# A change to a kernel

A Trainium2 kernel in raw Bass. Each change is traced through the code before it is run; then its result is given, and at the end why.

## The inputs

From the reference program:

~~~python
kernel_name = 'mk_gnn_resnorm_d4_gnn_r8_8b0f88'
~~~

The reference program's inputs, by name, type and shape:

~~~text
x: float32 [12500, 32]
src: int32 [212500]
dst: int32 [212500]
edge_attr_3: float32 [212500, 3]
L0_gnn_W1: float32 [32, 64]
L0_gnn_b1: float32 [64]
L0_gnn_W2: float32 [64, 64]
L0_gnn_b2: float32 [64]
L0_gnn_W3: float32 [64, 64]
L0_gnn_b3: float32 [64]
L0_gnn_W4: float32 [64, 32]
L0_gnn_b4: float32 [32]
L2_gnn_W1: float32 [64, 32, 32]
L2_gnn_R1: float32 [32, 32]
L2_gnn_b1: float32 [32]
L2_gnn_g1: float32 [32]
L2_gnn_be1: float32 [32]
L2_gnn_W2: float32 [64, 32, 32]
L2_gnn_R2: float32 [32, 32]
L2_gnn_b2: float32 [32]
L2_gnn_g2: float32 [32]
L2_gnn_be2: float32 [32]
L2_gnn_W3: float32 [64, 32, 32]
L2_gnn_R3: float32 [32, 32]
L2_gnn_b3: float32 [32]
L2_gnn_g3: float32 [32]
L2_gnn_be3: float32 [32]
L3_gnn_w: float32 [4, 32, 32]
L3_gnn_fc_w: float32 [1, 64]
L3_gnn_fc_b: float32 [1]
L3_gnn_bias: float32 [32]
~~~

## The kernel

This version passes the check below. Parts that the changes do not touch are left out, as marked.

~~~python
from contextlib import ExitStack
import concourse.bass as bass
from concourse import mybir
F32 = mybir.dt.float32
BF16 = mybir.dt.bfloat16
F16 = mybir.dt.float16
I32 = mybir.dt.int32
ALU = mybir.AluOpType
ACT = mybir.ActivationFunctionType
AX = mybir.AxisListType
P = 128
N = 12500
# ... lines 13 to 18 left out
G = 16
TW = 12
GW = 144
SUB = 4
SUBS = G // SUB
AHEAD = 8
BASIS_AT = (0, 2, 4, 6)
ET = 1664
RING = 4
TURNS = ET // (RING * G)
HALVES = RING * TURNS
WIN = P
# ... lines 31 to 36 left out
LINEAR = ["gin1", "gin2", "gcn1", "gcn2"]
LW = 12
DT = 832
DENSE = {"gin1": 416, "gin2": 640, "gcn1": DT, "gcn2": DT}
UNIT = {"gin1": 32, "gin2": 40, "gcn1": 32, "gcn2": 32}
NEAR_TURNS = {"gin1": 13, "gin2": 8, "gcn1": 13, "gcn2": 13}
# ... lines 43 to 46 left out
OCT = 8
HIS = 11
NCH = 9
CODES = NCH * HIS * LW
GROUP = NCH * HIS * LW * OCT
# ... lines 52 to 70 left out
def near_halves(p):
    return (ET - DENSE.get(p, 0)) // G
class Signal:
    WAY = ["close"]
    def __init__(self, sem, plan, lead=0, wide=None):
        self.sem, self.lead = sem, lead
        self.plans = {"close": plan, "wide": plan if wide is None else wide}
        self.bases = {}
        for way, events in self.plans.items():
            n, self.bases[way] = 0, {}
            for phase in events:
                self.bases[way][phase] = n
                n += events[phase]
    @property
    def plan(self):
        return self.plans[self.WAY[0]]
    def events(self, phase):
        return self.plan[phase]
    def done(self, phase, k):
        return k + (self.bases[self.WAY[0]][phase] + self.lead + 1)
def build(nc, x, src_tile, dst_tile, dst_base, half_base, src_row, dst_ext, attr_tile, gW1, gb1, gW2, gb2, gW3, gb3,
          gW4, gb4, sW, sR, sb_, sg, sbe, aw, fc_w, fc_b, abias, out):
    ctx = ExitStack()
    with ctx:
        def sb(name, shape, dt=F32):
            return ctx.enter_context(nc.sbuf_tensor(name, shape, dt))
        def sem(name):
            return ctx.enter_context(nc.semaphore(name))
# ... lines 99 to 108 left out
        ROW["gin2"], ROW["collect"] = HID, L3ROW
        PASSES = ["gin1", "gin2", "gcn1", "gcn2", "sp1", "sp2", "sp3", "collect", "apply"]
        SPLINE = ["sp1", "sp2", "sp3"]
        big = sb("big", [P, SCAL * ET])
        acc = big[:, 0:NP + WIN]
        rowch = big[:, :].rearrange("p (c e) -> p c e", c=SCAL)
        nodes = sb("nodes", [P, SCAL * ET])
        yn = nodes[:, 0:NT * C].rearrange("p (t c) -> p t c", c=C)
        rn = nodes[:, NT * C:2 * NT * C].rearrange("p (t c) -> p t c", c=C)
        tb_at = SCAL * ET - NT * HID
        tb_h = nodes[:, tb_at:tb_at + NT * HID].rearrange("p (t c) -> p t c", c=HID)
        tb = nodes[:, tb_at:tb_at + NT * C].rearrange("p (t c) -> p t c", c=C)
        tb_att = nodes[:, tb_at:tb_at + NT * L3ROW].rearrange("p (t c) -> p t c", c=L3ROW)
        tilech = nodes[:, :].rearrange("p (c t) -> p c t", c=SCAL)
        all_src = nodes[:, (SCAL - 1) * ET:].bitcast(I32)
        all_attr = nodes[:, (SCAL - 4) * ET:(SCAL - 1) * ET]
# ... lines 125 to 131 stand in the diff
        code = xc_flat[:, 0:DT]
        src_lo = xc_flat[:, DT:2 * DT]
        src_i = xc_flat[:, 2 * DT:3 * DT].bitcast(I32)
        low = xc_flat[:, 0:NT * HID // 2].bitcast(BF16).rearrange("p (t c) -> p t c", c=HID)
        staged_counts = nodes[:, 0:GROUP].bitcast(BF16).rearrange("p (s n) -> p s n", s=2)
        code_i = nodes[:, 0:CODES].bitcast(I32)
        src_hi = nodes[:, CODES:CODES + DT]
        x_left = nodes[:, 0:NT * C].rearrange("p (t c) -> p t c", c=C)
        code_at = GROUP
        code_oh = nodes[:, code_at:code_at + 2 * CODES].bitcast(BF16).rearrange("p (s n) -> p s n", s=4)
        code_at += 2 * CODES
        lo_oh = nodes[:, code_at:code_at + SUB * P].bitcast(BF16).rearrange("p (s t n) -> p s t n", s=2, n=P)
        code_at += SUB * P
        code_iota = nodes[:, code_at:code_at + CODES // 2].bitcast(F16)
        def piece(p, r):
            n = UNIT[p] // OCT * (GROUP // NCH)
# ... lines 148 to 190 left out
        oh_near2 = carve(2 * G * LW).rearrange("p (h t j) -> p h t j", h=2, j=LW)
# ... lines 192 to 196 left out
        oh_near1 = carve(2 * G * LW).rearrange("p (h t j) -> p h t j", h=2, j=LW)
# ... lines 198 to 261 left out
        abr = sb("abr", [P, C])
        idx = sb("idx", [P, RING, G], I32)
        car = sb("car", [P, SCAL])
        pen8 = sb("pen8", [P, SCAL])
        carr = sb("carr", [SCAL, P])
        penr = sb("penr", [SCAL, P])
        carry = sb("carry", [SCAL, P + 1])
        init = sb("init", [P, SCAL])
        ps = ctx.enter_context(nc.psum_tensor("ps", [P, 8, 512], F32))
        oh_close = ps[:, 6, 0:2 * G * TW].rearrange("p (h t j) -> p h t j", h=2, j=TW)
        places = ps[:, 7, 0:GW]
        weights = ps[:, 0:HEADS, 0:MOST]
        near_basis = ps[:, 7, 0:2 * G * KS].rearrange("p (h t k) -> p h t k", h=2, k=KS)
        halves, subs = HALVES, HALVES * SUBS
        AGGREGATES = [p for p in PASSES if p != "collect"]
        near_subs = {p: near_halves(p) * SUBS for p in LINEAR}
# ... lines 278 to 287 stand in the diff
        ut_ready = Signal(sem("ut_ready"), {}, lead=2, wide={p: subs for p in SPLINE})
        z_ready = Signal(sem("z_ready"), {}, lead=4, wide={p: 2 * subs for p in SPLINE})
        y_ready = Signal(sem("y_ready"), {}, lead=4 * SUBS, wide={p: 2 * subs for p in SPLINE})
        msg_ready = Signal(sem("msg_ready"), {}, wide={p: 2 * subs for p in SPLINE})
        v_ready = Signal(sem("v_ready"), {p: ET for p in SPLINE}, lead=2 * G, wide={})
        mom_ps = Signal(sem("mom_ps"), {p: ET for p in SPLINE}, lead=8, wide={})
        mom_added = Signal(sem("mom_added"), {p: ET for p in SPLINE}, lead=8, wide={})
        mom_zero = Signal(sem("mom_zero"), {p: halves + 2 for p in SPLINE}, wide={})
        agg_ps = Signal(sem("agg_ps"), {p: halves + 1 for p in SPLINE}, lead=2, wide={})
        agg_added = Signal(sem("agg_added"), {**{p: halves + 1 for p in SPLINE}, "apply": chunked}, lead=2, wide={})
        lo_made = Signal(sem("lo_made"), {"gin1": DT // SUB}, wide={})
        code_made = Signal(sem("code_made"), {"gin1": DT}, wide={})
        built = Signal(sem("built"), {"gin1": DT}, lead=4, wide={})
        evicted = Signal(sem("evicted"), {"gin1": DT}, lead=2, wide={})
        units = {p: DENSE[p] // UNIT[p] for p in UNIT}
        adds = {p: UNIT[p] for p in UNIT}
        piece_used = Signal(sem("piece_used"), {p: units[p] * NCH for p in UNIT}, lead=3, wide={})
        unit_added = Signal(sem("unit_added"), {p: units[p] * adds[p] for p in UNIT}, lead=2 * max(adds.values()), wide={})
# ... lines 306 to 321 left out
        scal_copied = Signal(sem("scal_copied"), {"collect": halves}, lead=RING)
# ... lines 323 to 329 left out
        bas_ready = Signal(sem("bas_ready"), {}, lead=2, wide={"gin1": halves})
# ... lines 331 to 346 left out
        NODE = ["gin1", "gin2", "gcn1", "gcn2", "sp1", "sp2", "sp3", "apply"]
        HIDDEN = ["gin1", "gin2"]
        hid_ps = Signal(sem("hid_ps"), {p: BLOCKS for p in HIDDEN})
        hid_ready = Signal(sem("hid_ready"), {p: BLOCKS for p in HIDDEN}, lead=2)
        fm_ps = Signal(sem("fm_ps"), {"gin1": BLOCKS})
        out_ps = Signal(sem("out_ps"), {p: BLOCKS for p in NODE}, lead=2)
        out_done = Signal(sem("out_done"), {p: BLOCKS for p in NODE}, lead=4)
        fm_done = Signal(sem("fm_done"), {"gin1": BLOCKS}, lead=1)
# ... lines 355 to 357 left out
        turned_ps = Signal(sem("turned_ps"), {p: BLOCKS for p in TURNED}, lead=2)
        turned = Signal(sem("turned"), {p: BLOCKS for p in TURNED}, lead=2)
        proj_ps = Signal(sem("proj_ps"), {p: BLOCKS for p in PROJ}, lead=2)
        proj_done = Signal(sem("proj_done"), {p: BLOCKS for p in PROJ}, lead=2)
# ... lines 362 to 365 left out
        cstaged = Signal(sem("cstaged"), {}, wide={"rows": SCAL, "tiles": HEADS})
        cturn_ps = Signal(sem("cturn_ps"), {}, lead=2, wide={"rows": SCAL, "tiles": HEADS})
        cturned = Signal(sem("cturned"), {}, lead=1, wide={"rows": SCAL, "tiles": HEADS})
        LEADS = {"pe": [sums_ready, ut_ps, z_ready, mom_ps, agg_ps, out_ps, turned_ps, proj_ps, cturn_ps],
                 "dve": [added, u_ready, y_ready, v_ready, mom_added, agg_added, bas_ready, out_done, proj_done,
# ... lines 371 to 373 left out
        def lead_in(eng, name):
            for s in LEADS[name]:
                eng.sem_inc(s.sem, s.lead)
# ... lines 377 to 389 left out
        def ring_uses(p, close, r):
            n = 0
            for q in PASSES[:PASSES.index(p)]:
                ring = ring_of(q, close)
                n += (near_halves(q) if close else halves) // ring if r < ring else 0
# ... lines 395 to 400 left out
        def gin1_subs(o):
            return [divmod(m, SUBS) for m in range(3 * o, 3 * o + 3)]
        def gin1_chunk(o, x, first):
            if first:
                c = 3 * (o - (STEPS - 3)) + x
            elif o == 0:
                c = 0 if x == 1 else NCH
            else:
                c = 2 * o - 1 + x if x < 2 else NCH
            return c if 0 <= c < NCH else None
        def gin1_loads(o, b, first):
            place = {(max(o, 1), 3): [2 * o + 1], (o, 6): [2 * o + 2]}
            if first:
                place = {(4, 3): [0, 1], (5, 3): [2], (5, 6): [3], (6, 0): [4], (6, 3): [5], (6, 6): [6], (7, 0): [7],
                         (7, 3): [8]}
            return [c for c in place.get((o, b), []) if c < NCH]
# ... lines 417 to 424 stand in the diff
            hpt = near_halves(p) // NEAR_TURNS[p]
            steps, left = [], [(j, s) for j in range(hpt) for s in range(SUBS)]
            for c in range(UPT * NCH):
                upto = (c + 1) * hpt * SUBS // (UPT * NCH)
                steps.append((divmod(c, NCH), [left.pop(0) for _ in range(upto - (hpt * SUBS - len(left)))]))
            return hpt, steps
        def hold(eng, name, s, value):
            eng.wait_ge(s, value)
            if name == "pool":
                eng.sem_inc(asked_pool, 1)
        def quarter_landed(eng, name, p, r, s, uses):
            hold(eng, name, quarter_in[r][s], uses * (16 * SUB) + 16 * SUB * TURNS * SPLINE.index(p))
        def half_landed(eng, name, p, r, uses):
            if p in SPLINE:
                for s in range(SUBS):
                    quarter_landed(eng, name, p, r, s, uses)
            else:
                hold(eng, name, gathered[p][r], uses * (16 * G))
        def rows(p, r):
            w = {"gin1": C + 4, "apply": L3ROW}.get(p) or ROW[p]
            return work[:, r * G * w:(r + 1) * G * w].rearrange("p (t c) -> p t c", c=w)
        def one_hot_rows(p):
            return oh if p in SPLINE or p == "apply" else oh_rows
        def acc_rows(p):
            return {"gin1": C + 1, "gin2": HID, "apply": P}.get(p, C)
        def flat(bank, n, rows_=P):
            return ps[0:rows_, bank:bank + -(-n // 512), :].rearrange("p b n -> p (b n)")[:, 0:n]
# ... lines 452 to 473 left out
        def _(sp):
# ... lines 475 to 485 left out
            def index_loads(p, close=True):
                near, ring = close and p in UNIT, ring_of(p, close)
                turns, hpt = (NEAR_TURNS[p], near_halves(p) // NEAR_TURNS[p]) if near else (TURNS, RING)
                first = DENSE[p] if near else 0
                if near and p == "gin1":
                    def load_idx(i, j):
                        r, use = j % ring, (hpt // ring) * i + j // ring
                        if not (isinstance(use, int) and use == 0):
                            sp.wait_ge(gathered[p][r], use * (16 * G))
                        sp.dma_start(idx[:, r, :],
                                     src_tile[:, bass.ds((hpt * i + j) * G + first, G)]).then_inc(idx_in[r], 16)
                    for j in range(ring):
                        load_idx(0, j)
                    with sp.Fori(0, turns - 1) as i:
                        for j in range(hpt):
                            load_idx(i, j + ring)
                    for j in range(hpt - ring):
                        load_idx(turns - 1, j + ring)
                    return
                with sp.Fori(0, turns) as i:
                    for j in range(hpt):
                        k, r, h = hpt * i + j, j % ring, j % 2
                        tile0 = k * G + first
                        use = (hpt // ring) * i + j // ring
                        if p != "apply":
# ... lines 511 to 520 left out
                        if p == "apply":
                            sp.wait_ge(u_ready.sem, u_ready.done(p, SUBS * (k - 2) + SUBS - 1))
                            sp.dma_start(rows(p, h).rearrange("p t c -> p (t c)"),
# ... lines 524 to 533 left out
            def load_rows(q, j):
                first, n, before = chunk_halves(q)
                k, m = first + j, before + j
                sp.wait_ge(u_ready.sem, u_ready.done("apply", SUBS * (m - 2) + SUBS - 1))
# ... lines 538 to 551 left out
            def rest(close):
# ... lines 553 to 579 left out
                if not close:
# ... lines 581 to 584 left out
                    index_loads("apply", close)
# ... lines 586 to 593 left out
        def _(pool):
# ... lines 595 to 605 left out
            def gathers(p, close=True):
                near, ring = close and p in UNIT, ring_of(p, close)
                turns, hpt = (NEAR_TURNS[p], near_halves(p) // NEAR_TURNS[p]) if near else (TURNS, RING)
                if near and p != "gin1":
                    before = LINEAR[LINEAR.index(p) - 1]
# ... lines 611 to 622 left out
                def half(k, r, use, held):
# ... lines 624 to 628 left out
                    else:
                        hold(pool, "pool", sums_ready.sem, sums_ready.done(p, SUBS * (k - ring) + SUBS - 1))
                    if not held:
                        hold(pool, "pool", idx_in[r], (use + 1) * 16 + 16 * ring_uses(p, close, r))
                    for t in range(G):
                        tile = (DENSE[p] if near else 0) + k * G + t if held else 0
                        place = all_src[:, tile:tile + 1] if held else idx[:, r, t:t + 1]
                        pool.indirect_dma_start(
                            out=rows(p, r)[:, t, 0:ROW[p]], out_offset=None, in_=TABLE[p],
                            in_offset=bass.IndirectOffsetOnAxis(ap=place, axis=0),
                        ).then_inc(quarter_in[r][t // SUB] if p in SPLINE else gathered[p][r], 16)
                if close and p not in ("gin1", "gin2"):
                    hold(pool, "pool", all_src_in, 16)
                    for k in range(near_halves(p) if near else HALVES):
                        half(k, k % ring, k // ring, True)
                    return
                with pool.Fori(0, turns) as i:
                    for j in range(hpt):
                        half(hpt * i + j, j % ring, (hpt // ring) * i + j // ring, False)
# ... lines 648 to 652 left out
        def _(pe):
# ... lines 654 to 659 left out
            def window_sums(p, k, h, s, rhs_row):
                g = SUBS * k + s
                pe.wait_ge(added.sem, added.done(p, SUB * (g - 2) + SUB - 1))
                for q in range(SUB):
                    m = acc_rows(p)
                    last = nc.tensor.matmul(ps[0:m, 6 + s % 2, q * WIN:(q + 1) * WIN], rhs_row(q),
                                            one_hot_rows(p)[:, h, s * SUB + q, :], start=True, stop=True)
                last.then_inc(sums_ready.sem, 1)
# ... lines 668 to 686 left out
            def edge_pass(p):
                with pe.Fori(0, TURNS) as i:
                    for r in range(RING):
                        k, h = RING * i + r, r % 2
                        hold(pe, "pe", onehot_ready.sem, onehot_ready.done(p, k))
                        if p in SPLINE:
                            turns_of_rows(p, k, 0)
                            turns_of_rows(p, k, 1)
                            for s in range(SUBS):
                                kernels_product(p, k, s, 0)
                                kernels_product(p, k, s, 1)
                                if s >= 1:
                                    message_sums(p, k, h, s - 1)
                                    if s + 1 < SUBS:
                                        turns_of_rows(p, k, s + 1)
                            message_sums(p, k, h, SUBS - 1)
                        elif p == "apply":
                            for s in range(SUBS):
                                hold(pe, "pe", u_ready.sem, u_ready.done(p, SUBS * k + s))
                                window_sums(p, k, h, s, lambda q: u0[:, s % 2, q, :])
                        else:
# ... lines 708 to 720 stand in the diff
                if b % SUB == 0:
                    hold(pe, "pe", lo_made.sem, lo_made.done("gin1", n // SUB))
                hold(pe, "pe", code_made.sem, code_made.done("gin1", n))
                pe.wait_ge(evicted.sem, evicted.done("gin1", n - 2))
                for q in range(3):
                    w = CODES // 3
                    last = nc.tensor.matmul(ps[:, 3 * (b % 2) + q, 0:w], lo_oh[:, (b // SUB) % 2, b % SUB, :],
                                            code_oh[:, b % 4, q * w:(q + 1) * w], start=True, stop=True)
                last.then_inc(built.sem, 1)
            def piece_product(p, c, r, landed, sides):
                groups = UNIT[p] // OCT
                hold(pe, "pe", piece_in[r], landed * 16)
                for hi in range(HIS):
                    t = c * HIS + hi
                    if t >= NT:
                        continue
                    got = piece(p, r)[:, :, hi * OCT * LW:(hi + 1) * OCT * LW]
                    for part, m, bank, at_ in sides if t < NT - 1 else sides[::-1]:
                        to = ps[0:m, bank, at_:at_ + UNIT[p] * LW].rearrange("p (g n) -> p g n", g=groups)
                        last = nc.tensor.matmul(to, part[:, t, 0:m], got, start=(t == 0 and m == sides[0][1]),
                                                stop=(t == NT - 1 and m == sides[0][1]))
                last.then_inc(piece_used.sem, 1)
            def near_gin1(p):
                hpt = near_halves(p) // NEAR_TURNS[p]
                def dense(unit, c):
                    if c == 0:
                        hold(pe, "pe", unit_added.sem, unit_added.done(p, adds[p] * unit - 1))
                    uses = (NCH + 1) // 2 if c % 2 == 0 else NCH // 2
# ... lines 749 to 760 stand in the diff
                            if c is not None:
                                dense(i, c)
                pe.wait_ge(parts_ready, 1)
                turn_(0, first=True)
                with pe.Fori(0, NEAR_TURNS[p] // 2) as i:
                    turn_(2 * i + 1)
                    turn_(2 * i + 2)
            def near_pass(p):
                hpt, steps = near_plan(p)
                npr, n_in = PIECES[p], pieces_before(p)
                pe.wait_ge(parts_ready, list(UNIT).index(p) + 1)
                with pe.Fori(0, NEAR_TURNS[p]) as i:
                    for c, ((u, ch), subs_) in enumerate(steps):
                        unit, r = UPT * i + u, c % npr
                        if ch == 0:
                            hold(pe, "pe", unit_added.sem, unit_added.done(p, adds[p] * (unit - 1) - 1))
                        sides = [(high_mid, P, u % 2, 0), (low, HID, u % 2, 0)] if p == "gin2" else [(parts3g, 3 * C, u % 2, 0)]
                        piece_product(p, ch, r, (UPT * NCH // npr) * i + (c // npr + 1 + n_in[r]), sides)
                        for j, s in subs_:
                            k, h, rr = hpt * i + j, j % 2, j % RING
# ... lines 781 to 787 stand in the diff
                    if part == 0:
                        hold(pe, "pe", mom_added.sem, mom_added.done(p, G * k - 1))
                        hold(pe, "pe", mom_zero.sem, mom_zero.done(p, k))
                        hold(pe, "pe", agg_added.sem, agg_added.done(p, k - 2))
                    for kk in range(part * SUBS, (part + 1) * SUBS):
                        last = nc.tensor.matmul(ps[0:C, 4 + h, 0:GW], wk[:, l, kk, :], mom[:, 1 - h, kk, 0:GW],
                                                start=(kk == 0), stop=(kk == K12 - 1))
                    if part == K12 // SUBS - 1:
                        last.then_inc(agg_ps.sem, 1)
                with pe.Fori(0, HALVES // 2) as i:
                    for h in range(2):
                        k = 2 * i + h
                        for t in range(G):
                            n, s = G * k + t, t // SUB
                            if t % SUB == 0:
                                hold(pe, "pe", u_ready.sem, u_ready.done(p, SUBS * k + s))
# ... lines 804 to 815 left out
            def half_sums(p, q):
                first, n, before = chunk_halves(q)
                with pe.Fori(0, n // 2) as i:
                    for h in range(2):
                        k = 2 * i + (h + before)
                        hold(pe, "pe", onehot_ready.sem, onehot_ready.done(p, k))
                        hold(pe, "pe", agg_added.sem, agg_added.done(p, k - 2))
                        for t in range(G):
# ... lines 824 to 828 left out
                            if t % SUB == SUB - 1:
                                last.then_inc(sums_ready.sem, 1)
# ... lines 831 to 880 left out
            def sums_complete(eng, name, p, close):
                if p in added.plan:
                    hold(eng, name, added.sem, added.done(p, added.events(p) - 1))
# ... lines 884 to 887 left out
            def node_phase(p, close):
# ... lines 889 to 891 left out
                def hidden_product(b):
                    hold(pe, "pe", hid_ready.sem, hid_ready.done(p, b - (1 if p == "gin1" else 2)))
                    weight, bank = (w1, 0) if p == "gin1" else (w3, 2 * (b % 2))
                    kk = (SPLIT1 if close else C) if p == "gin1" else 2 * HID if close else HID
                    for c0, c1 in block_halves:
                        last = nc.tensor.matmul(flat(bank, BN, HID)[:, c0:c1], weight[0:kk, :],
# ... lines 898 to 901 left out
                for b in range(BLOCKS):
# ... lines 903 to 916 left out
                    for j in range(BT):
# ... lines 918 to 922 left out
                        elif p == "apply":
# ... lines 924 to 946 left out
            def rest(close):
                (near_gin1 if close else edge_pass)("gin1")
                if close:
                    pe.wait_ge(evicted.sem, evicted.done("gin1", DT - 1))
# ... lines 951 to 953 left out
                for p in LINEAR[1:]:
# ... lines 955 to 965 left out
                if close:
                    for q in range(len(STARTS)):
# ... lines 968 to 970 left out
                        half_sums("apply", q)
                else:
                    chunk_turns("rows", SCAL)
                    carries()
                    chunk_turns("tiles", HEADS)
                    edge_pass("apply")
                node_phase("apply", close)
            two_ways(pe, rest, [asked])
        @block.scalar
        def _(act):
# ... lines 981 to 1002 left out
            def hidden(p):
                bias = {"gin1": b1c, "gin2": b3c}[p]
                def relu(b):
                    bank = 0 if p == "gin1" else 2 * (b % 2)
                    hold(act, "act", hid_ps.sem, hid_ps.done(p, b))
                    hold(act, "act", out_ps.sem, out_ps.done(p, b - 2))
                    nc.scalar.activation(hid[0:HID, b % 2, :], flat(bank, BN, HID), ACT.Relu,
# ... lines 1010 to 1024 left out
                        act.wait_ge(bas_ready.sem, bas_ready.done("gin1", k))
                        act.dma_start(basis_d[:, bass.ds(k * (G * BASIS), G * BASIS)],
                                      bas[:, h, :, :].rearrange("p t k -> p (t k)")).then_inc(bas_out[h], 16)
            def store_counts():
# ... lines 1029 to 1036 left out
                def turn_(i, first=False, last=False):
                    for o in range(STEPS):
                        k, h = STEPS * i + o, o % 2
                        out_ = staged_counts[:, h, :].rearrange("p (q m t w) -> p q m t w", q=3, t=OCT, w=LW)
                        for b in range(OCT):
# ... lines 1042 to 1044 left out
                            nc.scalar.activation(out_[:, :, :, b, :],
                                                 ps[:, 3 * (b % 2):3 * (b % 2) + 3, 0:CODES // 3]
                                                 .rearrange("p q (m w) -> p q m w", w=LW), ACT.Copy).then_inc(evicted.sem, 1)
                            for c in gin1_loads(o, b, first):
                                load_piece(i, c)
                        act.wait_ge(evicted.sem, evicted.done("gin1", OCT * k + OCT - 1))
# ... lines 1051 to 1089 left out
            def collect():
                with act.Fori(0, TURNS) as i:
                    for r in range(RING):
                        k = RING * i + r
                        hold(act, "act", gathered["collect"][r], (i + 1) * (16 * G))
                        act.dma_start(edge_rows[:, bass.ds(k * (G * L3ROW), G * L3ROW)],
                                      rows("collect", r).rearrange("p t c -> p (t c)")).then_inc(rows_out[r], 16)
                        nc.scalar.activation(tilech[:, :, bass.ds(k * G, G)],
                                             rows("collect", r)[:, :, C:L3ROW].rearrange("p t c -> p c t"),
                                             ACT.Copy).then_inc(scal_copied.sem, 1)
            def collect_in_chunks():
                def keep(k):
                    r, got = k % RING, []
                    hold(act, "act", gathered["collect"][r], (k // RING + 1) * (16 * G))
                    act.dma_start(edge_rows[:, k * (G * L3ROW):(k + 1) * (G * L3ROW)],
                                  rows("collect", r).rearrange("p t c -> p (t c)")).then_inc(rows_out[r], 16)
                    for q in range(len(STARTS)):
                        first, n, _ = chunk_halves(q)
                        if first <= k < first + n:
                            to = tile_of[q % 2][:, :, (k - first) * G:(k - first + 1) * G]
                            last = nc.scalar.activation(to, rows("collect", r)[:, :, C:L3ROW].rearrange("p t c -> p c t"), ACT.Copy)
# ... lines 1111 to 1130 left out
            def chunk_turns(name, n):
                with act.Fori(0, n // 2) as i:
                    for h in range(2):
# ... lines 1134 to 1136 left out
                        if name == "rows":
# ... lines 1138 to 1150 left out
            def rest(close):
# ... lines 1152 to 1164 left out
                for p in ("gcn1", "gcn2"):
                    turn(LINEAR[LINEAR.index(p) - 1])
# ... lines 1167 to 1178 left out
                else:
                    collect()
                    chunk_turns("rows", SCAL)
# ... lines 1182 to 1187 left out
        def _(dve):
# ... lines 1189 to 1215 left out
            def over_tiles(row):
                return row.unsqueeze(1).broadcast_to([P, NT, C])
# ... lines 1218 to 1283 left out
            def node_phase(p, close):
                if p in added.plan:
                    dve.wait_ge(added.sem, added.done(p, added.events(p) - 1))
# ... lines 1287 to 1292 left out
                for b in range(BLOCKS):
# ... lines 1294 to 1302 left out
                    elif p == "apply":
# ... lines 1304 to 1335 left out
            def one_hots(p, k, h):
                hold(dve, "dve", sums_ready.sem, sums_ready.done(p, SUBS * (k - 2) + SUBS - 1))
                v.tensor_tensor(one_hot_rows(p)[:, h, :, :], iota_f[:, 0:WIN].unsqueeze(1).broadcast_to([P, G, WIN]),
                                loc[:, bass.ds(k * G, G)].unsqueeze(2).broadcast_to([P, G, WIN]),
                                ALU.is_equal).then_inc(onehot_ready.sem, 1)
            def one_hots_ahead(p, k, h, s):
                hold(dve, "dve", sums_ready.sem, sums_ready.done(p, SUBS * (k - 2) + s))
                tiles = slice(s * SUB, (s + 1) * SUB)
                ins = v.tensor_tensor(oh_rows[:, h, tiles, :], iota_f[:, 0:WIN].unsqueeze(1).broadcast_to([P, SUB, WIN]),
                                      loc[:, bass.ds(k * G + s * SUB, SUB)].unsqueeze(2).broadcast_to([P, SUB, WIN]),
                                      ALU.is_equal)
                if s == SUBS - 1:
                    ins.then_inc(onehot_ready.sem, 1)
            def add_windows(p, k, s, firsts):
                m, g = acc_rows(p), SUBS * k + s
                hold(dve, "dve", sums_ready.sem, sums_ready.done(p, g))
                for q in range(SUB):
                    window = acc[0:m, bass.ds(firsts[s * SUB + q], WIN)]
                    dve.wait_ge(added.sem, added.done(p, SUB * g + q - 1))
                    v.tensor_tensor(window, window, ps[0:m, 6 + s % 2, q * WIN:(q + 1) * WIN], ALU.add)\
                     .then_inc(added.sem, 1)
            def weight_rows(p, k, h, r, s, close=False, uses=None):
# ... lines 1358 to 1360 left out
                if p == "apply":
                    hold(dve, "dve", sums_ready.sem, sums_ready.done(p, g - 2))
# ... lines 1363 to 1369 left out
                v.tensor_tensor(u0[:, s % 2, :, :].rearrange("p t (a c) -> p t a c", c=C),
                                rows(p, r)[:, t0:t0 + SUB, 0:C].unsqueeze(2).broadcast_to([P, SUB, 4, C]),
# ... lines 1372 to 1383 left out
            def edge_pass(p):
                if p in LINEAR:
                    for s in range(SUBS):
                        one_hots_ahead(p, 0, 0, s)
                with dve.Fori(0, TURNS) as i:
                    tl = TurnLink(i, 4 * RING) if p == "gin1" else None
                    for r in range(RING):
                        k, h = RING * i + r, r % 2
                        dve.load(regs, base[0:1, bass.ds(k * G, G)])
                        firsts = [dve.snap(r, min_val=0, max_val=N) for r in regs]
                        if p in SPLINE:
# ... lines 1395 to 1399 left out
                            for s in range(SUBS):
# ... lines 1401 to 1404 left out
                                if s >= 1:
                                    add_windows(p, k, s - 1, firsts)
                            add_windows(p, k, SUBS - 1, firsts)
                        elif p == "apply":
# ... lines 1409 to 1412 left out
                            for s in range(SUBS):
                                add_windows(p, k, s, firsts)
                                if s + 2 < SUBS:
                                    weight_rows(p, k, h, h, s + 2)
                        else:
                            if p == "gin1":
                                make_basis(tl, 2 * i + r // 2, h)
                            for s in range(SUBS):
                                add_windows(p, k, s, firsts)
                                one_hots_ahead(p, k + 1, 1 - h, s)
                if p == "gin1":
                    tl.close(TURNS)
            def near_one_hots(p, k, h):
                hold(dve, "dve", sums_ready.sem, sums_ready.done(p, SUBS * (k - 2) + SUBS - 1))
                v.tensor_tensor(oh_near(p)[:, h, :, :], iota_f[:, 0:LW].unsqueeze(1).broadcast_to([P, G, LW]),
                                loc[:, bass.ds(k * G + DENSE[p], G)].unsqueeze(2).broadcast_to([P, G, LW]),
                                ALU.is_equal).then_inc(onehot_ready.sem, 1)
# ... lines 1430 to 1442 stand in the diff
                    hold(dve, "dve", built.sem, built.done("gin1", n - SUB - 1))
                    for q in range(SUB):
                        ins = v.tensor_scalar(lo_oh[:, (b // SUB) % 2, q, :], code_iota[:, 0:P],
                                              src_lo[:, bass.ds(n + q, 1)], None, ALU.is_equal)
                    ins.then_inc(lo_made.sem, 1)
                hold(dve, "dve", built.sem, built.done("gin1", n - 4))
                v.tensor_scalar(code_oh[:, b % 4, :], code_iota, code[:, bass.ds(n, 1)], None,
                                ALU.is_equal).then_inc(code_made.sem, 1)
            def near_gin1(p):
                hpt = near_halves(p) // NEAR_TURNS[p]
                def add_octs(unit, octs, n_added):
                    dve.wait_ge(added.sem, added.done(p, n_added - 1))
                    add_unit(p, unit, [(SPLIT1, 7, 0)], octs)
                    dve.wait_ge(unit_added.sem, unit_added.done(p, adds[p] * unit + OCT * (octs[-1] + 1) - 1))
                def turn_(i, first=False, last=False):
                    for o in range(STEPS):
                        n, n_added = OCT * (STEPS * i + o), SUB * SUBS * hpt * i + 3 * SUB * o
# ... lines 1460 to 1468 stand in the diff
                                code_one_hots(n + 4 + 2 * x, 4 + 2 * x)
                                code_one_hots(n + 5 + 2 * x, 5 + 2 * x)
                        if not (last and o == STEPS - 1):
                            for b in range(4):
                                code_one_hots(n + OCT + b, b)
                        if not first and o >= STEPS - OCTS + 1:
                            add_octs(i, [o - (STEPS - OCTS + 1)], n_added + 3 * SUB)
                    if first:
                        add_octs(0, list(range(OCTS - 1)), SUB * SUBS * hpt)
                    if last:
                        add_octs(i, [OCTS - 1], SUB * SUBS * hpt * (i + 1))
                OCTS, turns = UNIT[p] // OCT, NEAR_TURNS[p]
                near_one_hots(p, 0, 0)
                for b in range(4):
                    code_one_hots(b, b)
                turn_(0, first=True)
# ... lines 1485 to 1489 left out
            def add_unit(p, unit, sides, octs=None):
                octs = range(UNIT[p] // OCT) if octs is None else octs
                hold(dve, "dve", piece_used.sem, piece_used.done(p, NCH * unit + (NCH - 1)))
                for t0 in (oct_ * OCT for oct_ in octs):
                    firsts = firsts_from(unit * UNIT[p] + t0, OCT)
                    for t in range(OCT):
                        for e, (m, bank, from_) in enumerate(sides):
                            n = adds[p] * unit + (t0 + t) * len(sides) + e
                            at_ = from_ + (t0 + t) * LW
                            window = acc[0:m, bass.ds(firsts[t], LW)]
                            dve.wait_ge(unit_added.sem, unit_added.done(p, n - 1))
                            v.tensor_tensor(window, window, ps[0:m, bank, at_:at_ + LW], ALU.add)\
                             .then_inc(unit_added.sem, 1)
            def near_pass(p):
                hpt, steps = near_plan(p)
                turns = NEAR_TURNS[p]
                def add_octs(unit, u, octs, n_added):
                    dve.wait_ge(added.sem, added.done(p, n_added - 1))
                    add_unit(p, unit, [(P if p == "gin2" else 3 * C, u % 2, 0)], octs)
                    dve.wait_ge(unit_added.sem, unit_added.done(
                        p, adds[p] * unit + OCT * (octs[-1] + 1) - 1))
                def turn_(i, first=False):
                    n_added = 0
                    for (u, ch), subs_ in steps:
# ... lines 1514 to 1526 stand in the diff
                add_octs(UPT * turns - 1, UPT - 1, list(range(UNIT[p] // OCT)), added.events(p))
            def split_rows(p):
                if p == "gin1":
                    high, mid, lo = (parts1[:, :, q:q + C] for q in (0, C + 1, 2 * C + 1))
                    left, src = x_left, xn[:, :, :]
                    link(v.memset(parts1[:, :, C:C + 1], 1.0))
                elif p == "gin2":
                    dve.wait_ge(stored, 16 * PARTS)
                    high, mid, lo, left, src = (high_mid[:, :, 0:HID], high_mid[:, :, HID:], low, tb_h, tb_h)
                else:
                    high, mid, lo = (parts3g[:, :, q * C:(q + 1) * C] for q in range(3))
                    left, src = xc[:, :, :], tb
                link(v.tensor_copy(high, src))
                link(v.tensor_tensor(left, src, high, ALU.subtract))
                link(v.tensor_copy(mid, left))
                link(v.tensor_tensor(lo, left, mid, ALU.subtract))
                dve.sem_inc(parts_ready, 1)
            def moments(p):
                def close_one_hots(k, h):
                    v.tensor_tensor(oh_close[:, h, :, :], iota_f[:, 0:TW].unsqueeze(1).broadcast_to([P, G, TW]),
                                    loc[:, bass.ds(k * G, G)].unsqueeze(2).broadcast_to([P, G, TW]),
# ... lines 1548 to 1578 left out
                def add_moments(k, h, t, at_):
# ... lines 1580 to 1583 left out
                    to = mom[:, h, :, bass.ds(at_, TW)]
# ... lines 1585 to 1641 left out
            def half_sums(p, q):
                first, n, before = chunk_halves(q)
                def add_half(j, h, to_node):
                    m = j + before
                    hold(dve, "dve", sums_ready.sem, sums_ready.done(p, SUBS * m + SUBS - 1))
# ... lines 1647 to 1649 left out
                def weigh(j, h, uses):
                    m = j + before
                    hold(dve, "dve", sums_ready.sem, sums_ready.done(p, SUBS * (m - 2) + SUBS - 1))
                    v.tensor_tensor(near_half[:, h, :, :], places.unsqueeze(1).broadcast_to([P, G, GW]),
                                    xc_flat[:, bass.ds((j + first) * G, G)].unsqueeze(2).broadcast_to([P, G, GW]),
                                    ALU.is_equal).then_inc(onehot_ready.sem, 1)
                    hold(dve, "dve", rows_in[h], uses * 16)
                    for s in range(SUBS):
                        hold(dve, "dve", sums_ready.sem, sums_ready.done(p, SUBS * (m - 1) + s))
# ... lines 1659 to 1676 left out
            def chunk_turns(name, n):
                with dve.Fori(0, n // 2) as i:
                    for h in range(2):
                        c = 2 * i + h
                        hold(dve, "dve", cturn_ps.sem, cturn_ps.done(name, c - 2))
                        if name == "rows":
# ... lines 1683 to 1776 left out
            for r in range(RING):
                link(v.memset(rows("gin1", r)[:, :, C:], 1.0))
# ... lines 1779 to 1787 left out
            link(v.memset(loc[:, ET:], 0.0))
# ... lines 1789 to 1794 left out
            link(v.tensor_tensor(loc[:, 0:ET], target.bitcast(I32), first_target.bitcast(I32), ALU.subtract))
# ... lines 1796 to 1798 left out
            link(v.scalar_tensor_tensor(target, target, float(LW - GW), loc[:, 0:ET], ALU.add, ALU.max))
# ... lines 1800 to 1804 left out
            link(v.tensor_scalar(far_i[:, :], far[0:1, :], LW - 0.5, None, ALU.is_gt))
# ... lines 1806 to 1810 left out
            def rest(close):
# ... lines 1812 to 1817 left out
                if close:
# ... lines 1819 to 1824 left out
                    link(v.scalar_tensor_tensor(code, src_hi, float(LW), loc[:, 0:DT], ALU.mult, ALU.add))
                    split_rows("gin1")
                    near_gin1("gin1")
                    dve.wait_ge(unit_added.sem, unit_added.done("gin1", unit_added.events("gin1") - 1))
# ... lines 1829 to 1832 left out
                dve.wait_ge(added.sem, added.done("gin1", added.events("gin1") - 1))
# ... lines 1834 to 1844 left out
                dve.wait_ge(fm_done.sem, fm_done.done("gin1", BLOCKS - 1))
# ... lines 1846 to 1890 left out
                if close:
                    link(v.memset(acc[:, :], 0.0))
                    places_in_half()
                    for q in range(len(STARTS)):
                        attention_chunk(q)
                        half_sums("apply", q)
                else:
# ... lines 1898 to 1901 left out
                    chunk_turns("rows", SCAL)
# ... lines 1903 to 1906 left out
                    edge_pass("apply")
                node_phase("apply", close)
# ... lines 1909 to 1951 left out
~~~

## The check

Each version is built for the chip and then run in the instruction-level simulator with its race detector on. The run must end, and the outputs must be finite and agree with the reference within bounds. A version can fail by a data race, a semaphore race, a deadlock, NaN or inf, wrong values, a read of memory that it has not written, or a refusal by the build. The simulator fills memory that was never written with NaN and refuses most reads of bytes that still belong to an earlier tile.

## Change 1, to the kernel above

~~~diff
--- before.py
+++ after.py
@@ -125,7 +125,7 @@
         xn = sb("xn", [P, NT, C])
         xc_flat = sb("xc", [P, NT * C])
         xc = xc_flat[:, :].rearrange("p (t c) -> p t c", c=C)
-        loc = sb("loc", [P, ET + G])
+        loc = sb("loc", [P, ET + 2 * G])
         firsts_of = sb("firsts_of", [33, ET], I32)
         base = firsts_of[0:1, :]
         offs = firsts_of[32:33, :]
@@ -278,10 +278,10 @@
         every = {p: subs for p in AGGREGATES}
         made_u = {p: subs for p in SPLINE + ["apply"]}
         chunked = sum(SIZES) // G
-        onehot_ready = Signal(sem("onehot_ready"), {**{p: near_halves(p) + 1 for p in LINEAR}, "apply": chunked},
+        onehot_ready = Signal(sem("onehot_ready"), {**{p: near_halves(p) + (1 if p == "gin1" else 2) for p in LINEAR}, "apply": chunked},
                               wide={p: halves + (p in LINEAR) for p in AGGREGATES})
         sums_ready = Signal(sem("sums_ready"), {**near_subs, "apply": chunked * SUBS}, lead=RING * SUBS, wide=every)
-        added = Signal(sem("added"), {p: SUB * near_subs[p] for p in LINEAR}, lead=2 * SUB,
+        added = Signal(sem("added"), {p: SUB * near_subs[p] for p in LINEAR}, lead=SUBS * SUB,
                        wide={p: ET for p in AGGREGATES})
         u_ready = Signal(sem("u_ready"), {**made_u, "apply": chunked * SUBS}, lead=RING * SUBS, wide=made_u)
         ut_ps = Signal(sem("ut_ps"), {}, lead=2, wide={p: subs for p in SPLINE})
@@ -417,8 +417,8 @@
         def moment_place(t):
             at_ = 256 * (t % 2)
             return ps[:, (t // 2) % SUB, at_:at_ + K12 * TW]
-        def sums_bank(p, s):
-            return 6 if p == "gin1" else 6 + s % 2
+        def sums_place(bank, x):
+            return lambda m, q: ps[0:m, bank, (x * SUB + q) * LW:(x * SUB + q + 1) * LW]
         def oh_near(p):
             return oh_near1 if p == "gin1" else oh_near2
         def near_plan(p):
@@ -708,13 +708,10 @@
                             hold(pe, "pe", gathered[p][r], (i + 1) * (16 * G))
                             for s in range(SUBS):
                                 window_sums(p, k, h, s, lambda q: rows(p, r)[:, s * SUB + q, 0:acc_rows(p)])
-            def near_sums(p, k, h, s, row):
-                g = SUBS * k + s
-                bank = sums_bank(p, s)
-                pe.wait_ge(added.sem, added.done(p, SUB * (g - (1 if p == "gin1" else 2)) + SUB - 1))
+            def near_sums(p, h, s, place, row):
                 for q in range(SUB):
                     m = acc_rows(p)
-                    last = nc.tensor.matmul(ps[0:m, bank, q * LW:(q + 1) * LW], row(q),
+                    last = nc.tensor.matmul(place(m, q), row(q),
                                             oh_near(p)[:, h, s * SUB + q, :], start=True, stop=True)
                 last.then_inc(sums_ready.sem, 1)
             def build_counts(n, b):
@@ -749,12 +746,14 @@
                     piece_product(p, c, c % 2, unit * uses + (c // 2 + 1), [(parts1, SPLIT1, 7, 0)])
                 def turn_(i, first=False):
                     for o in range(STEPS):
+                        pe.wait_ge(added.sem, added.done(p, SUB * (SUBS * hpt * i + 3 * o) - 1))
                         for x, (j, s) in enumerate(gin1_subs(o)):
                             k, h, r = hpt * i + j, j % 2, j % 3
                             if s == 0:
                                 hold(pe, "pe", onehot_ready.sem, onehot_ready.done(p, k))
                                 hold(pe, "pe", gathered[p][r], ((hpt // 3) * i + (j // 3 + 1)) * (16 * G))
-                            near_sums(p, k, h, s, lambda q: rows(p, r)[:, s * SUB + q, 0:acc_rows(p)])
+                            near_sums(p, h, s, sums_place(6, x), lambda q: rows(p, r)[:, s * SUB + q, 0:acc_rows(p)])
+                        for x in range(3):
                             for b in range(3 * x, min(3 * x + 3, OCT)):
                                 build_counts(OCT * (STEPS * i + o) + b, b)
                             c = gin1_chunk(o, x, first)
@@ -781,7 +780,8 @@
                             if s == 0:
                                 hold(pe, "pe", onehot_ready.sem, onehot_ready.done(p, k))
                                 hold(pe, "pe", gathered[p][rr], ((hpt // RING) * i + (j // RING + 1)) * (16 * G))
-                            near_sums(p, k, h, s, lambda q: rows(p, rr)[:, s * SUB + q, 0:acc_rows(p)])
+                                pe.wait_ge(added.sem, added.done(p, SUB * SUBS * (k - 1) - 1))
+                            near_sums(p, h, s, sums_place(6 + h, s), lambda q: rows(p, rr)[:, s * SUB + q, 0:acc_rows(p)])
             def moments(p):
                 l = SPLINE.index(p)
                 def times_kernels(k, h, part):
@@ -1430,13 +1430,12 @@
             def firsts_from(tile0, n):
                 dve.load(regs[0:n], base[0:1, bass.ds(tile0, n)])
                 return [dve.snap(reg, min_val=0, max_val=N) for reg in regs[0:n]]
-            def add_near(p, k, s, firsts):
+            def add_near(p, k, s, firsts, place):
                 m, g = acc_rows(p), SUBS * k + s
-                hold(dve, "dve", sums_ready.sem, sums_ready.done(p, g))
                 for q in range(SUB):
                     window = acc[0:m, bass.ds(firsts[q], LW)]
                     dve.wait_ge(added.sem, added.done(p, SUB * g + q - 1))
-                    v.tensor_tensor(window, window, ps[0:m, sums_bank(p, s), q * LW:(q + 1) * LW], ALU.add)\
+                    v.tensor_tensor(window, window, place(m, q), ALU.add)\
                      .then_inc(added.sem, 1)
             def code_one_hots(n, b):
                 if b % SUB == 0:
@@ -1460,9 +1459,10 @@
                         if o == 0 and not first:
                             add_octs(i - 1, [OCTS - 1], n_added)
                         firsts = firsts_from(n_added + DENSE[p], 3 * SUB)
+                        hold(dve, "dve", sums_ready.sem, sums_ready.done(p, SUBS * hpt * i + (3 * o + 2)))
                         for x, (j, s) in enumerate(gin1_subs(o)):
                             k = hpt * i + j
-                            add_near(p, k, s, firsts[SUB * x:SUB * (x + 1)])
+                            add_near(p, k, s, firsts[SUB * x:SUB * (x + 1)], sums_place(6, x))
                             if s == 0:
                                 near_one_hots(p, k + 1, (j + 1) % 2)
                             if x < 2:
@@ -1514,13 +1514,15 @@
                         if 1 <= ch <= UNIT[p] // OCT and not (first and u == 0):
                             add_octs(UPT * i + (u - 1), (u - 1) % UPT, [ch - 1], SUB * (SUBS * hpt * i + n_added))
                         for j, s in subs_:
-                            k = hpt * i + j
-                            add_near(p, k, s, firsts_from(k * G + (s * SUB + DENSE[p]), SUB))
+                            k, h = hpt * i + j, j % 2
                             if s == 0:
-                                near_one_hots(p, k + 1, (j + 1) % 2)
+                                hold(dve, "dve", sums_ready.sem, sums_ready.done(p, SUBS * k + SUBS - 1))
+                                near_one_hots(p, k + 2, h)
+                            add_near(p, k, s, firsts_from(k * G + (s * SUB + DENSE[p]), SUB), sums_place(6 + h, s))
                             n_added += 1
                 dve.wait_ge(acc_clear, BLOCKS * list(UNIT).index(p))
-                near_one_hots(p, 0, 0)
+                for k in range(2):
+                    near_one_hots(p, k, k)
                 turn_(0, first=True)
                 with dve.Fori(1, turns) as i:
                     turn_(i)
~~~

### Trace

1. Hunks in order.
- `loc` grows from `ET + G` to `ET + 2 * G` columns, 64 bytes more per partition.
- `onehot_ready` plans `near_halves + 2` events for gin2, gcn1 and gcn2, and +1 for gin1. `added` gets lead 16 instead of 8.
- `sums_bank` becomes `sums_place(bank, x)`, columns `(4x+q)*12` on.
- `near_sums` loses its `added` wait and takes a place.
- PE gin1: one `added` wait per step, three `near_sums` in bank 6, then the builds and dense chunks.
- PE `near_pass`: one `added` wait per half, bank `6 + h`.
- `add_near` loses its `sums_ready` hold.
- DVE gin1: one hold per step, on sub 3o+2.
- DVE `near_pass`: at s == 0, a hold on the whole half, then one-hots for k+2, then the adds; two halves of one-hots are made before the loop.

2. Constants. `near_halves`: gin1 (1664-416)/16 = 78, gin2 64, gcn 52. Halves per turn: 6, 8, 4. gin1 has 24 subs per turn at 3 per step, so STEPS is 8, and 8*8*13 = 832 = DT agrees. With 16 units (gin2) and 26 units (gcn) over 8 and 13 turns, UPT is 2.

3. Does `loc` cover the one-hots made ahead? `near_one_hots` reads from `k*G + DENSE[p]`. gin2's last k is 65: 1040+640 = 1680, ending at 1696. gcn's last is 53: 848+832 = 1680, ending at 1696. `ET + 2*G` is 1696. gin1's last k is 78: 1664 to 1680. The bytes past ET are written by `v.memset(loc[:, ET:], 0.0)`, an open slice that grows with the tensor. Closed. The SBUF total cannot be formed; growth is 64 bytes.

4. Event counts. `near_pass` makes 2 one-hots first, then one per half: 64+2 and 52+2, as planned. gin1 makes 1 + 78. `added` counts are unchanged, since each window still increments once. The lead enters both `done` and `lead_in`, and `added` is in the dve list. Lowest waits: gin1 i=0, o=0 asks `done(-1)` = 16, met by the lead. gin2 k=0 asks `done(-17)` = base + 0 = 1248, a positive value already reached.

5. PSUM shapes. gin1 uses columns 0 to 144 of bank 6. `near_pass` uses 4*4*12 = 192 columns of bank 6 or 7. Every matmul there has `start=True, stop=True` and adds onto nothing, so clearing the bank's written bits harms no other sub. The accumulating groups are elsewhere: gin1 dense in bank 7, and the other dense sums in banks 0 and 1.

6. gin1: can PE write bank 6 while DVE reads it? At turn i, step o, PE waits `added.done(p, SUB*(24i+3o) - 1)`, every window of all earlier steps. For i=0, o=1 that is event 11, the last of step 0. DVE reads only after `sums_ready.done(24i + 3o+2)`, the last of the step's three subs; TensorE matmuls complete in program order by the Trainium skill's TensorE page, so the earlier two have landed. The next bank 6 write needs all 12 adds. The builds and dense products that overlap the reads use other banks. This also covers the bank collision rule of the PSUM page. Closed.

7. gin1: does holding the third sub first make a cycle? Step o needs one-hots for any half starting in it. Half j starts in step floor(4j/3); its one-hot is made at s == 0 of half j-1, in step floor((4j-4)/3), at least one step earlier. Half 0 is made before the loop. So step 1 (subs 3, 4, 5) needs k=1, made in step 0. The gather of half k needs sums of k-3. DVE's `code_one_hots(n+4)` waits for build n, which PE reaches right after the three `near_sums`, needing codes from the previous step. n+7 waits for build n+3, whose code comes from the previous step. The codes for the next step wait for builds n+4 to n+7, made from codes of this step. Dense chunk 0 at o=0, x=1 waits for unit i-1 added; DVE does `add_octs(i - 1, [OCTS - 1], ...)` before its new hold. No cycle. The last turn ends alike, with no more codes at step 7.

8. gin1 one-hot overwrite: `near_one_hots(k+1)` replaces half k-1 and holds `sums_ready` for sub 4(k-1)+3. PE cannot be reading k-1 by then. Closed.

9. `near_pass` banks. PE at s == 0 of half k waits `done(16*(k-1) - 1)`, all windows through half k-2, the last user of bank 6+h. k=2 asks for event 15, the end of half 0. Within half k no wait is needed, as DVE reads nothing of it before `sums_ready.done(4k+3)`. DVE at k-1 is in the other bank. For k=0 the wait does not itself cover the last 16 windows of the earlier pass; `sums_complete` has PE wait `added.events(p) - 1`, and DVE reaches the new pass's one-hots after its node phase. Half 1 asks `done(-1)`.

10. `near_pass` one-hots. k+2 goes into slot h, which half k used. It is preceded by a hold on sub 4k+3, so PE has finished with the slot. The initial pair goes to slots 0 and 1; `near_one_hots` for k=1 holds sub -1, the last sum of the previous pass. Slot 1 is now written before DVE's first turn. Both slots belong to one `carve`; what else shares those bytes is in lines left out, so no fault is drawn from it.

11. `near_pass` cycle through the dense units. DVE at the first sub of a half now waits for the fourth, while PE may cross a `ch == 0` step that waits for unit U-2 to be added.
- gin2, 32 subs in 18 steps, cumulative 1,3,5,7,8,10,12,14,16,17,19,21,23,24,26,28,30,32. Halves span steps 0-2, 2-4, 5-6, 7-8, 9-11, 11-13, 14-15, 16-17. None spans from step 8 into 9 or from 17 into the next 0. At step 9 PE needs the unit whose octs DVE adds in steps 1 to 5; at the next step 0, the one added in steps 10 to 14.
- DVE enters each of those steps with `add_octs` ahead of its subs, and step 5's fifth oct comes before its hold on half 2. The PE work it waits for crosses no unit boundary.
- gcn, 16 subs: halves span steps 1-4, 5-8, 10-13, 14-17. Octs are added in steps 1-4 and 10-13. Again no half crosses step 9 or 0.
One-hot k comes from half k-2, so PE has what it needs for half k. Gathers need half k-4. No cycle.

12. Accumulator order. `add_near` still waits `added.done(SUB*g + q - 1)` before each window, and `add_octs` waits `added` and then `unit_added`. In `near_pass`, `n_added` increments after each sub and add_octs comes before the subs of a step, so its wait names only windows already issued. `firsts_from` is evaluated after the one-hots and just before the adds, so the registers hold that sub's bases. Operands stay legal: one PSUM input per VectorE add, fp32, on `0:m` partitions.

13. Forecast: no fault is met. The riskiest new access is the set of adds without their own hold, reading bank 6+h over a whole half; it is closed by the hold on `SUBS * k + SUBS - 1` and PE's wait on `SUB * SUBS * (k - 1) - 1`. What remains is the unseen layout around slot 1 of `oh_near2` and the SBUF total. The version is expected to pass.

Verdict before the run: it passes the check (chance of passing: 85 in 100).

### Result

The version passed the check. It also gave the right result on a Trainium2 chip.

## Why change 1 passed

A near version failed with a data race:

~~~text
PsumBankConflict: PSUM bank conflict (core 0): PE WRITE(ps) and the earlier DVE READ(ps) both use PSUM bank 6, partitions 0-31, and nothing orders them: the earlier instruction is DVE instruction #73 and engine PE is only synchronized with DVE instructions through #68.
Prior Instruction I-46235 : DVE TensorTensor out=[dt.float32@big_set:R[DVE_tmp_46238][[13312, 33], [1, 12]]] in=[dt.float32@big_set:R[DVE_tmp_46238][[13312, 33], [1, 12]], dt.float32@ps_set+3108:[[4096, 33], [1, 12]]] op=AluOpType.add  update:S[added]++1
[cut]
~~~

From that version to this one (the hunks that bear on the fault; 4 others are left out):

~~~diff
--- before.py
+++ after.py
@@ -418,7 +418,6 @@
             at_ = 256 * (t % 2)
             return ps[:, (t // 2) % SUB, at_:at_ + K12 * TW]
-        def sums_place(p, h, s):
-            bank, at_ = (6, (SUBS * h + s) * SUB * LW) if p == "gin1" else (6 + s % 2, (2 * h + s // 2) * SUB * LW)
-            return lambda m, q: ps[0:m, bank, at_ + q * LW:at_ + (q + 1) * LW]
+        def sums_place(bank, x):
+            return lambda m, q: ps[0:m, bank, (x * SUB + q) * LW:(x * SUB + q + 1) * LW]
         def oh_near(p):
             return oh_near1 if p == "gin1" else oh_near2
@@ -710,8 +709,5 @@
                             for s in range(SUBS):
                                 window_sums(p, k, h, s, lambda q: rows(p, r)[:, s * SUB + q, 0:acc_rows(p)])
-            def near_sums(p, k, h, s, row):
-                g = SUBS * k + s
-                place = sums_place(p, h, s)
-                pe.wait_ge(added.sem, added.done(p, SUB * (g - 2 * SUBS) + SUB - 1))
+            def near_sums(p, h, s, place, row):
                 for q in range(SUB):
                     m = acc_rows(p)
@@ -751,4 +747,5 @@
                 def turn_(i, first=False):
                     for o in range(STEPS):
+                        pe.wait_ge(added.sem, added.done(p, SUB * (SUBS * hpt * i + 3 * o) - 1))
                         for x, (j, s) in enumerate(gin1_subs(o)):
                             k, h, r = hpt * i + j, j % 2, j % 3
@@ -756,5 +753,6 @@
                                 hold(pe, "pe", onehot_ready.sem, onehot_ready.done(p, k))
                                 hold(pe, "pe", gathered[p][r], ((hpt // 3) * i + (j // 3 + 1)) * (16 * G))
-                            near_sums(p, k, h, s, lambda q: rows(p, r)[:, s * SUB + q, 0:acc_rows(p)])
+                            near_sums(p, h, s, sums_place(6, x), lambda q: rows(p, r)[:, s * SUB + q, 0:acc_rows(p)])
+                        for x in range(3):
                             for b in range(3 * x, min(3 * x + 3, OCT)):
                                 build_counts(OCT * (STEPS * i + o) + b, b)
@@ -1432,7 +1431,6 @@
                 dve.load(regs[0:n], base[0:1, bass.ds(tile0, n)])
                 return [dve.snap(reg, min_val=0, max_val=N) for reg in regs[0:n]]
-            def add_near(p, k, h, s, firsts):
-                m, g, place = acc_rows(p), SUBS * k + s, sums_place(p, h, s)
-                hold(dve, "dve", sums_ready.sem, sums_ready.done(p, g))
+            def add_near(p, k, s, firsts, place):
+                m, g = acc_rows(p), SUBS * k + s
                 for q in range(SUB):
                     window = acc[0:m, bass.ds(firsts[q], LW)]
@@ -1462,7 +1460,8 @@
                             add_octs(i - 1, [OCTS - 1], n_added)
                         firsts = firsts_from(n_added + DENSE[p], 3 * SUB)
+                        hold(dve, "dve", sums_ready.sem, sums_ready.done(p, SUBS * hpt * i + (3 * o + 2)))
                         for x, (j, s) in enumerate(gin1_subs(o)):
                             k = hpt * i + j
-                            add_near(p, k, j % 2, s, firsts[SUB * x:SUB * (x + 1)])
+                            add_near(p, k, s, firsts[SUB * x:SUB * (x + 1)], sums_place(6, x))
                             if s == 0:
                                 near_one_hots(p, k + 1, (j + 1) % 2)
~~~

The easiest place to break is gin1, where all near sums share bank 6, so TensorE must not refill it while VectorE still reads it. Different columns give no protection. The Trainium skill's PSUM page and the message both state the rule by bank and 32-partition quadrant.

The near version gave each sub its own columns, `(SUBS * h + s) * SUB * LW` of bank 6. It let TensorE run ahead with `added.done(p, SUB * (g - 2 * SUBS) + SUB - 1)`, which orders only the reuse of the same columns. VectorE held for its own sub alone. The message's read at `ps_set+3108` on 33 partitions is 3072 + 36: bank 6, columns 36 to 47, the fourth window of a sub with h=0, s=0. The conflicting write is not named; likely it was a matmul of another sub in that bank.

This version alternates the whole bank. TensorE waits `added.done(p, SUB * (SUBS * hpt * i + 3 * o) - 1)`, so every earlier window has been added, and then writes three subs. VectorE reads only after `sums_ready.done(p, SUBS * hpt * i + (3 * o + 2))`, the third sub. TensorE matmuls complete in program order, by the TensorE page, so the first two have landed too. The count builds, moved behind those sums, use banks 0 to 5, and the dense product bank 7, so they may overlap the adds.

The trace in hindsight. The forecast was right. Step 6 decided it: for o=1 of the first turn the wait names event 11, the last of the first 12 adds, and VectorE's hold names the step's third sub. Step 7 rightly showed that this longer hold closes no cycle. 

Step 9 leaned on `sums_complete`, whose call sites are left out, for the change from one pass to the next. Step 10 left open what shares bytes with `oh_near2`, and step 3 left the SBUF total unformed. The pass settles all three for the build and the simulator; the chip run gave the right result but proves no ordering by itself.

To carry over. When near sums from TensorE are packed into one PSUM bank at different columns, check that the reader's wait covers the last write of the batch and the writer's wait covers the last read of the previous batch, counted per bank and not per column range.
